# Moving the transposed mixing matrix to another PSUM bank and re-gating the TensorE transposes in a pipelined two-layer graph kernel

A Trainium2 kernel in raw Bass, reviewed for correctness before it was run.

## The reference

~~~python
import numpy as np
import jax
import jax.numpy as jnp
def _softmax(x, axis=-1):
    return jax.nn.softmax(x, axis=axis)
def _gelu(x):
    return jax.nn.gelu(x, approximate=True)
def _silu(x):
    return jax.nn.silu(x)
def _sigmoid(x):
    return jax.nn.sigmoid(x)
def _layernorm(x, axis=-1, eps=1e-05):
    m = jnp.mean(x, axis=axis, keepdims=True)
    v = jnp.var(x, axis=axis, keepdims=True)
    return (x - m) / jnp.sqrt(v + eps)
def _scatter_add(tgt, idx, src, axis=0):
    return tgt.at[idx].add(src)
def _segment_sum(src, seg, n):
    return jax.ops.segment_sum(src, seg, n)
kernel_name = 'mk_adj_resnorm_d2_adj_r2_678535'
def setup_inputs(seed: int=0):
    np.random.seed(seed)
    _w = jnp.asarray
    def _rec_inputs():
        import jax
        import jax.numpy as jnp
        _gk = jax.random.key(seed)
        x = -9.229e-05 + 0.9999 * jax.random.normal(jax.random.fold_in(_gk, 1), (128, 64, 512), jnp.float32)
        _a = jax.random.bernoulli(jax.random.fold_in(_gk, 2), 0.0625, (64, 64))
        _a = jnp.logical_or(_a, jnp.swapaxes(_a, -1, -2))
        _a = jnp.logical_or(_a, jnp.eye(64, dtype=bool))
        _af = _a.astype(jnp.float32)
        adj = _af
        return (x, adj)
    x, adj = _rec_inputs()
    def _L0_gnn_setup():
        import jax, jax.numpy as jnp
        import numpy as np
        DIM = 199
        K_HOP = 3
        def _khop_support(n, k):
            A = np.eye(n, dtype=np.float64)
            idx = np.arange(n)
            A[idx, (idx + 1) % n] = 1.0
            A[(idx + 1) % n, idx] = 1.0
            S = np.linalg.matrix_power(A, k)
            return (S > 0).astype(np.float32)
        key = jax.random.key(seed)
        kx, kk = jax.random.split(key)
        batch, n, f = (128, DIM, 512)
        x = jax.random.normal(kx, (batch, n, f), dtype=jnp.float32)
        support = jnp.asarray(_khop_support(n, K_HOP))
        limit = float(np.sqrt(6.0 / (n + n)))
        kernel = jax.random.uniform(kk, (n, n), minval=-limit, maxval=limit, dtype=jnp.float32)
        bias = jnp.zeros((f,), dtype=jnp.float32)
        return {'x': x, 'support': support, 'kernel': kernel, 'bias': bias}
    _L0_gnn_all = _L0_gnn_setup()
    _L0_gnn_in = {k: v for k, v in _L0_gnn_all.items() if k in ('bias',)}
    del _L0_gnn_all
    def _L1_gnn_setup():
        import jax, jax.numpy as jnp
        import numpy as np
        EPS = 1e-08
        def _row_stochastic_causal(A, causal_mask):
            A = A * causal_mask
            deg = jnp.maximum(A.sum(axis=-1, keepdims=True), EPS)
            return A / deg
        key = jax.random.key(seed)
        k = jax.random.split(key, 5)
        B, N, D = (4, 1024, 512)
        s = 1.0 / np.sqrt(D)
        h = jax.random.normal(k[0], (B, N, D), dtype=jnp.float32)
        W_lang = jax.random.normal(k[1], (D, D), dtype=jnp.float32) * s
        W_grav = jax.random.normal(k[2], (D, D), dtype=jnp.float32) * s
        W_V = jax.random.normal(k[3], (D, D), dtype=jnp.float32) * s
        W_O = jax.random.normal(k[4], (D, D), dtype=jnp.float32) * s
        causal_mask = jnp.tril(jnp.ones((N, N), dtype=jnp.float32))
        gate_logit = jnp.zeros((), jnp.float32)
        log_sigma = jnp.zeros((), jnp.float32)
        return {'h': h, 'causal_mask': causal_mask, 'W_lang': W_lang, 'W_grav': W_grav, 'W_V': W_V, 'W_O': W_O, 'gate_logit': gate_logit, 'log_sigma': log_sigma}
    _L1_gnn_all = _L1_gnn_setup()
    _L1_gnn_in = {k: v for k, v in _L1_gnn_all.items() if k in ('W_lang', 'W_grav', 'W_V', 'W_O', 'gate_logit', 'log_sigma')}
    del _L1_gnn_all
    return {'x': x, 'adj': adj, 'L0_gnn_bias': _L0_gnn_in['bias'], 'L1_gnn_W_lang': _L1_gnn_in['W_lang'], 'L1_gnn_W_grav': _L1_gnn_in['W_grav'], 'L1_gnn_W_V': _L1_gnn_in['W_V'], 'L1_gnn_W_O': _L1_gnn_in['W_O'], 'L1_gnn_gate_logit': _L1_gnn_in['gate_logit'], 'L1_gnn_log_sigma': _L1_gnn_in['log_sigma']}
def reference(x, adj, L0_gnn_bias, L1_gnn_W_lang, L1_gnn_W_grav, L1_gnn_W_V, L1_gnn_W_O, L1_gnn_gate_logit, L1_gnn_log_sigma):
    import jax
    import jax.numpy as jnp
    def _L0_gnn_ref(x, support, kernel, bias):
        import jax, jax.numpy as jnp
        import numpy as np
        DIM = 199
        K_HOP = 3
        def _khop_support(n, k):
            A = np.eye(n, dtype=np.float64)
            idx = np.arange(n)
            A[idx, (idx + 1) % n] = 1.0
            A[(idx + 1) % n, idx] = 1.0
            S = np.linalg.matrix_power(A, k)
            return (S > 0).astype(np.float32)
        W = support * kernel
        out = jnp.einsum('bnf,nm->bmf', x, W)
        out = out + bias
        return out
    def _L1_gnn_ref(h, causal_mask, W_lang, W_grav, W_V, W_O, gate_logit, log_sigma):
        import jax, jax.numpy as jnp
        import numpy as np
        EPS = 1e-08
        def _row_stochastic_causal(A, causal_mask):
            A = A * causal_mask
            deg = jnp.maximum(A.sum(axis=-1, keepdims=True), EPS)
            return A / deg
        z_l = jnp.einsum('bnd,ed->bne', h, W_lang)
        z_g = jnp.einsum('bnd,ed->bne', h, W_grav)
        v = jnp.einsum('bnd,ed->bne', h, W_V)
        N = h.shape[-2]
        not_eye = 1.0 - jnp.eye(N, dtype=h.dtype)
        zn = z_l / jnp.maximum(jnp.linalg.norm(z_l, axis=-1, keepdims=True), EPS)
        A_l = jnp.maximum(jnp.einsum('bnd,bmd->bnm', zn, zn), 0.0) * not_eye
        sq = jnp.sum(z_g * z_g, axis=-1, keepdims=True)
        d2 = jnp.maximum(sq + jnp.swapaxes(sq, -1, -2) - 2.0 * jnp.einsum('bnd,bmd->bnm', z_g, z_g), 0.0)
        sigma = jnp.exp(log_sigma)
        A_g = jnp.exp(-d2 / (2.0 * sigma * sigma)) * not_eye
        K_l = _row_stochastic_causal(A_l, causal_mask)
        K_g = _row_stochastic_causal(A_g, causal_mask)
        w_l = jax.nn.sigmoid(gate_logit)
        K = w_l * K_l + (1.0 - w_l) * K_g
        out = jnp.einsum('bnm,bmd->bnd', K, v)
        return jnp.einsum('bnd,ed->bne', out, W_O)
    x = _layernorm(x + _L0_gnn_ref(x, adj, adj, L0_gnn_bias), axis=-1)
    x = _layernorm(x + _L1_gnn_ref(x, adj, L1_gnn_W_lang, L1_gnn_W_grav, L1_gnn_W_V, L1_gnn_W_O, L1_gnn_gate_logit, L1_gnn_log_sigma), axis=-1)
    return x
_drawn_inputs = setup_inputs
def setup_inputs(seed=0):
    import zlib
    import numpy as np
    out = dict(_drawn_inputs(seed))
    spreads = {'L0_gnn_bias': (0.0, 0.1)}
    factors = {}
    for name, (base, spread) in spreads.items():
        noise = np.random.default_rng([zlib.crc32(name.encode()), seed]).standard_normal(out[name].shape)
        drawn = base * np.exp(spread * noise) if base else spread * noise
        out[name] = jnp.asarray(drawn.astype(out[name].dtype))
    for name, factor in factors.items():
        out[name] = (out[name] * factor).astype(out[name].dtype)
    return out
~~~

## The kernel before

This version deadlocked:

~~~text
DeadlockException: Deadlock detected!
simulate(): machine quiescent with 52 timeline(s) still parked — deadlock:
  core 0 I-2204: parked on SemWait { wait: SyncWait { sync_type: semaphore, id: 132, ant_name: Some("proj_done"), wait_mode: sem_ge_imm, wait_value: Some(17), wait_reg: None }, receive_overhead_ns: 8 }
  core 0 I-2206: parked on DeviceAcquire { device: Engine { engine: Activation, component: WAIT_STAGE }, role: OTHER, parts: DeviceParts { mask: 65535, mode: 0 } }
  core 0 I-2207: parked on DeviceAcquire { device: Engine { engine: Activation, component: WAIT_STAGE }, role: OTHER, parts: DeviceParts { mask: 65535, mode: 0 } }
  core 0 I-2209: parked on DeviceAcquire { device: Engine { engine: Activation, component: WAIT_STAGE }, role: OTHER, parts: DeviceParts { mask: 65535, mode: 0 } }
  core 0 I-2211: parked on DeviceAcquire { device: Engine { engine: Activation, component: WAIT_STAGE }, role: OTHER, parts: DeviceParts { mask: 65535, mode: 0 } }
  core 0 I-2213: parked on DeviceAcquire { device: Engine { engine: Activation, component: WAIT_STAGE }, role: OTHER, parts: DeviceParts { mask: 65535, mode: 0 } }
  core 0 I-2215: parked on DeviceAcquire { device: Engine { engine: Activation, component: WAIT_STAGE }, role: OTHER, parts: DeviceParts { mask: 65535, mode: 0 } }
  core 0 I-2217: parked on DeviceAcquire { device: Engine { engine: Activation, component: WAIT_STAGE }, role: OTHER, parts: DeviceParts { mask: 65535, mode: 0 } }
[cut]
~~~

~~~python
import concourse.bass as bass
from concourse import mybir
from contextlib import ExitStack
def bass_two_layer_graph_resnorm(
    nc: bass.Bass,
    x: bass.AP,
    adj: bass.AP,
    bias: bass.AP,
    w_lang: bass.AP,
    w_grav: bass.AP,
    w_v: bass.AP,
    w_o: bass.AP,
    gate_logit: bass.AP,
    log_sigma: bass.AP,
    out: bass.AP,
):
    fp32 = mybir.dt.float32
    fp32r = mybir.dt.float32r
    ALU = mybir.AluOpType
    ACT = mybir.ActivationFunctionType
    B, N, D = x.shape
    R = 128
    NP = 4
    NG = B * N // (R * NP)
    DC = D // R
    GT = NP * R
    LN_EPS = 1e-5
    EPS = 1e-8
    L, G = 0, 1
    NBLK = DC * (DC + 1) // 2
    ROW_AT = [i * DC - i * (i - 1) // 2 for i in range(DC)]
    PROJ = [(L, 3), (L, 0), (L, 2), (L, 1), (G, 3), (G, 0), (G, 2), (G, 1)] + [("u", p) for p in range(NP)]
    NPROJ = len(PROJ)
    NRING = 3
    NSETUP = 2 * DC + 2 * DC
    assert NG % 2 == 0 and NPROJ % NRING == 0
    x_v = x.rearrange("(g p b) n f -> g (b n) p f", p=NP, b=2)
    out_v = out.rearrange("(g p b) n f -> g (b n) p f", p=NP, b=2)
    ctx = ExitStack()
    with ctx:
        def sb(name, shape, dt=fp32):
            return ctx.enter_context(nc.sbuf_tensor(name, shape, dt))
        def pb(name):
            return ctx.enter_context(nc.psum_tensor(name, [R, 512], fp32))
        def sem(name):
            return ctx.enter_context(nc.semaphore(name))
        ident = sb("ident", [R, R])
        off_diag = sb("off_diag", [R, R])
        adj_bd = sb("adj_bd", [R, R])
        mask = sb("mask", [R, R])
        mix = sb("mix", [R, R])
        mix_hi = sb("mix_hi", [R, R], fp32r)
        mix_lo = sb("mix_lo", [R, R], fp32r)
        bias_bc = sb("bias_bc", [R, D])
        gates = sb("gates", [R, 2])
        gate_e = sb("gate_e", [R, 2])
        gate_t = sb("gate_t", [R, 4])
        neg_inv = sb("neg_inv", [R, 1])
        mixw = sb("mixw", [R, 4])
        pow_half = sb("pow_half", [R, 4])
        T_hi = [sb(f"T_hi{s}", [R, NBLK, R], fp32r) for s in (L, G)]
        T_lo = [sb(f"T_lo{s}", [R, NBLK, R], fp32r) for s in (L, G)]
        M_hi = sb("M_hi", [R, DC, D], fp32r)
        M_lo = sb("M_lo", [R, DC, D], fp32r)
        x_sb = sb("x_sb", [R, NP, D])
        x_hi = sb("x_hi", [R, NP, D], fp32r)
        x_lo = sb("x_lo", [R, NP, D], fp32r)
        y_sb = sb("y_sb", [R, 2, D])
        h_sb = [sb(f"h_sb{i}", [R, NP, D]) for i in range(2)]
        hT_hi = [sb(f"hT_hi{i}", [R, DC, GT], fp32r) for i in range(2)]
        hT_lo = [sb(f"hT_lo{i}", [R, DC, GT], fp32r) for i in range(2)]
        yT_hi = sb("yT_hi", [R, DC, 2, GT], fp32r)
        yT_lo = sb("yT_lo", [R, DC, 2, GT], fp32r)
        u_hi = sb("u_hi", [R, NP, D], fp32r)
        u_lo = sb("u_lo", [R, NP, D], fp32r)
        P_sb = [sb(f"P_sb{q}", [R, 2, 2, R]) for q in range(2)]
        diag_scr = sb("diag_scr", [R, 4, R])
        S2 = sb("S2", [R, 2, 2, R])
        X0 = sb("X0", [R, 2, R])
        X_l = sb("X_l", [R, 2, R])
        negd = sb("negd", [R, 2, R])
        E_g = sb("E_g", [R, 2, R])
        X_g = sb("X_g", [R, 2, R])
        K_l = sb("K_l", [R, 2, R])
        K_sb = sb("K_sb", [R, 2, R])
        KT_hi = sb("KT_hi", [R, 2, R], fp32r)
        KT_lo = sb("KT_lo", [R, 2, R], fp32r)
        sq = [sb(f"sq{q}", [R, 2, 2]) for q in range(2)]
        sq_floor = [sb(f"sq_floor{q}", [R, 2, 2]) for q in range(2)]
        norms = [sb(f"norms{q}", [R, 2, 2]) for q in range(2)]
        exp_bias = [sb(f"exp_bias{q}", [R, 2]) for q in range(2)]
        floors = [sb(f"floors{q}", [R, 4]) for q in range(2)]
        sums = sb("sums", [R, 4])
        dens = sb("dens", [R, 4])
        recs = sb("recs", [R, 4])
        coef = sb("coef", [R, 4])
        y_bn = sb("y_bn", [R, NP, 6])
        y_mv = sb("y_mv", [R, NP, 2])
        y_ve = sb("y_ve", [R, NP])
        y_rs = sb("y_rs", [R, NP])
        y_nb = sb("y_nb", [R, NP])
        z_bn = sb("z_bn", [R, NP, 6])
        z_mv = sb("z_mv", [R, NP, 2])
        z_ve = sb("z_ve", [R, NP])
        z_rs = sb("z_rs", [R, NP])
        z_nb = sb("z_nb", [R, NP])
        z_sb = sb("z_sb", [R, 2, D])
        o_sb = sb("o_sb", [R, NP, D])
        w_raw = [sb("w_raw", [R, DC, D]), o_sb, h_sb[1]]
        yT_w = [t[:, :, :, :].rearrange("p a s t -> p (a s t)") for t in (yT_hi, yT_lo)]
        def half(view, k):
            return view[:, k * DC * D:(k + 1) * DC * D].rearrange("p (c d) -> p c d", c=DC)
        W_hi = [half(yT_w[0], 0), half(yT_w[0], 1), u_hi[:, :, :], hT_hi[1][:, :, :]]
        W_lo = [half(yT_w[1], 0), half(yT_w[1], 1), u_lo[:, :, :], hT_lo[1][:, :, :]]
        ring = [pb(f"ring{i}") for i in range(NRING)]
        bank_x = pb("bank_x")
        bank_k = pb("bank_k")
        bank_p = pb("bank_p")
        bank_pt = pb("bank_pt")
        bank_r = pb("bank_r")
        p_ps = bank_p[:, :].rearrange("r (p s c) -> r p s c", p=2, s=2)
        pt_ps = bank_pt[:, :].rearrange("r (p s c) -> r p s c", p=2, s=2)
        row_ps = bank_r[:, :].rearrange("r (s p c) -> r s p c", p=2, s=2)
        kt_ps = bank_r[:, 0:2 * R].rearrange("r (p c) -> r p c", p=2)
        w_loaded = [sem(f"w_loaded{i}") for i in range(4)]
        adj_zeroed = sem("adj_zeroed")
        adj_loaded = sem("adj_loaded")
        bias_loaded = sem("bias_loaded")
        gates_loaded = sem("gates_loaded")
        ident_ready = sem("ident_ready")
        pow_ready = sem("pow_ready")
        mix_steps = sem("mix_steps")
        gate_exp = sem("gate_exp")
        gate_steps = sem("gate_steps")
        w_hi_done = sem("w_hi_done")
        w_lo_done = sem("w_lo_done")
        setup_done = sem("setup_done")
        setup_hi = sem("setup_hi")
        setup_split = sem("setup_split")
        x_loaded = sem("x_loaded")
        x_hi_done = sem("x_hi_done")
        x_lo_done = sem("x_lo_done")
        l0_done = sem("l0_done")
        y_added = sem("y_added")
        y_counted = sem("y_counted")
        y_stats = sem("y_stats")
        y_ve_done = sem("y_ve_done")
        y_rs_done = sem("y_rs_done")
        y_scale = sem("y_scale")
        h_ready = sem("h_ready")
        hT_done = sem("hT_done")
        hT_hi_done = sem("hT_hi_done")
        hT_split = sem("hT_split")
        proj_done = sem("proj_done")
        proj_hi = sem("proj_hi")
        proj_split = sem("proj_split")
        gram_done = sem("gram_done")
        p_copied = sem("p_copied")
        sq_done = sem("sq_done")
        floor_done = sem("floor_done")
        norm_done = sem("norm_done")
        cols_ready = sem("cols_ready")
        pt_done = sem("pt_done")
        rows_done = sem("rows_done")
        s2_done = sem("s2_done")
        x0_done = sem("x0_done")
        xl_done = sem("xl_done")
        negd_done = sem("negd_done")
        exp_done = sem("exp_done")
        xg_done = sem("xg_done")
        dens_done = sem("dens_done")
        recs_done = sem("recs_done")
        coef_done = sem("coef_done")
        kl_done = sem("kl_done")
        k_done = sem("k_done")
        kt_done = sem("kt_done")
        kt_hi_done = sem("kt_hi_done")
        kt_split = sem("kt_split")
        ku_done = sem("ku_done")
        z_added = sem("z_added")
        z_counted = sem("z_counted")
        z_stats = sem("z_stats")
        z_ve_done = sem("z_ve_done")
        z_rs_done = sem("z_rs_done")
        z_scale = sem("z_scale")
        o_ready = sem("o_ready")
        stored = [sem(f"stored{p}") for p in range(NP)]
        block = ctx.enter_context(nc.Block())
        def parts(hi, lo, hi2, lo2):
            return [(hi, hi2), (hi, lo2), (lo, hi2)]
        def settle(engine):
            engine.nop(nofuse=True)
        @block.sync
        def _(sp):
            sp.wait_ge(adj_zeroed, 1)
            for b in range(2):
                s = slice(b * N, (b + 1) * N)
                sp.dma_start(adj_bd[s, s], adj).then_inc(adj_loaded, 16)
            sp.dma_start(x_sb[:, :, :], x_v[0]).then_inc(x_loaded, 16)
            for i, w in enumerate((w_lang, w_grav, w_v)):
                sp.dma_start(w_raw[i][:, :, :], w.rearrange("(c p) d -> p c d", p=R)).then_inc(w_loaded[i], 16)
            sp.dma_start(bias_bc[:, :], bias.partition_broadcast(R)).then_inc(bias_loaded, 16)
            sp.dma_start(gates[:, 0:1], gate_logit.partition_broadcast(R)).then_inc(gates_loaded, 16)
            sp.dma_start(gates[:, 1:2], log_sigma.partition_broadcast(R)).then_inc(gates_loaded, 16)
            sp.wait_ge(x_lo_done, NP)
            sp.dma_start(x_sb[:, :, :], x_v[1]).then_inc(x_loaded, 16)
            sp.wait_ge(w_lo_done, 1)
            sp.dma_start(w_raw[0][:, :, :], w_o.rearrange("(c p) d -> p c d", p=R)).then_inc(w_loaded[3], 16)
            def load(g):
                sp.wait_ge(x_lo_done, NP * g)
                sp.dma_start(x_sb[:, :, :], x_v[g]).then_inc(x_loaded, 16)
            def store(g):
                for p in range(NP):
                    sp.wait_ge(o_ready, NP * g + p + 1)
                    sp.dma_start(out_v[g][:, p, :], o_sb[:, p, :]).then_inc(stored[p], 16)
            load(2)
            with sp.Fori(1, NG - 2, 1) as g:
                store(g - 1)
                load(g + 2)
            store(NG - 3)
            store(NG - 2)
            store(NG - 1)
            for p in range(NP):
                sp.wait_ge(stored[p], 16 * NG)
        @block.tensor
        def _(pe):
            def layer0(g, p):
                pe.wait_ge(x_lo_done, NP * g + p + 1)
                if p:
                    pe.wait_ge(y_added, NP * g + p)
                for n, (w, r) in enumerate(parts(mix_hi, mix_lo, x_hi, x_lo)):
                    last = pe.matmul(bank_x[:, :], w[:, :], r[:, p, :], start=n == 0, stop=n == 2)
                last.then_inc(l0_done, 1)
            def transpose_h(g, par, p):
                pe.wait_ge(h_ready, NP * g + p + 1)
                if p >= 2:
                    pe.wait_ge(hT_split, NP * g + p - 1)
                elif p == 0:
                    pe.wait_ge(y_added, NP * g + NP)
                bank = (bank_x, bank_k)[p % 2]
                for c in range(DC):
                    last = pe.transpose(bank[:, c * R:(c + 1) * R], h_sb[par][:, p, c * R:(c + 1) * R], ident[:, :])
                last.then_inc(hT_done, 1)
            def project(g, par, k):
                kind, j = PROJ[k]
                if k == 0:
                    pe.wait_ge(hT_split, NP * g + NP)
                if isinstance(g, int) and g == 0 and k < NRING:
                    pe.wait_ge(setup_split, NSETUP)
                else:
                    pe.wait_ge(proj_split, NPROJ * g + k - NRING + 1)
                bank = ring[k % NRING]
                if kind == "u":
                    s = slice(j * R, (j + 1) * R)
                    terms = [(a[:, i, s], b[:, i, :]) for i in range(DC)
                             for a, b in parts(hT_hi[par], hT_lo[par], M_hi, M_lo)]
                else:
                    terms = [(a[:, ROW_AT[i] + j - i, :], b[:, i, :]) for i in range(j + 1)
                             for a, b in parts(T_hi[kind], T_lo[kind], hT_hi[par], hT_lo[par])]
                for n, (a, b) in enumerate(terms):
                    last = pe.matmul(bank[:, :], a, b, start=n == 0, stop=n == len(terms) - 1)
                last.then_inc(proj_done, 1)
            def gram(g, par, q):
                pe.wait_ge(proj_split, NPROJ * g + 2 * DC)
                if not (isinstance(g, int) and g == 0 and q == 0):
                    pe.wait_ge(p_copied, 2 * g + q)
                for pp in range(2):
                    s = slice((2 * q + pp) * R, (2 * q + pp + 1) * R)
                    terms = [(a[:, i, s], b[:, i, :, s]) for i in range(DC)
                             for a, b in parts(hT_hi[par], hT_lo[par], yT_hi, yT_lo)]
                    for n, (a, b) in enumerate(terms):
                        last = pe.matmul(p_ps[:, pp, :, :], a, b, start=n == 0, stop=n == len(terms) - 1)
                last.then_inc(gram_done, 1)
            def transpose_p(g, q):
                d = 2 * g + q
                pe.wait_ge(p_copied, d + 1)
                if not (isinstance(g, int) and g == 0 and q == 0):
                    pe.wait_ge(s2_done, d)
                for pp in range(2):
                    for s in (L, G):
                        last = pe.transpose(pt_ps[:, pp, s, :], P_sb[q][:, pp, s, :], ident[:, :])
                last.then_inc(pt_done, 1)
                pe.wait_ge(cols_ready, d + 1)
                if not (isinstance(g, int) and g == 0 and q == 0):
                    pe.wait_ge(kt_split, d)
                for s, col in ((L, norms[q][:, 1, :]), (G, sq[q][:, G, :])):
                    for pp in range(2):
                        last = pe.transpose(row_ps[:, s, pp, :], col[:, pp:pp + 1].to_broadcast([R, R]), ident[:, :])
                last.then_inc(rows_done, 1)
            def transpose_k(g, q):
                pe.wait_ge(k_done, 2 * g + q + 1)
                for pp in range(2):
                    last = pe.transpose(kt_ps[:, pp, :], K_sb[:, pp, :], ident[:, :])
                last.then_inc(kt_done, 1)
            def apply_k(g, p):
                pe.wait_ge(kt_split, 2 * g + p // 2 + 1)
                pe.wait_ge(proj_split, NPROJ * g + 2 * DC + p + 1)
                if p:
                    pe.wait_ge(z_added, NP * g + p)
                for n, (a, b) in enumerate(parts(KT_hi, KT_lo, u_hi, u_lo)):
                    last = pe.matmul(bank_k[:, :], a[:, p % 2, :], b[:, p, :], start=n == 0, stop=n == 2)
                last.then_inc(ku_done, 1)
            def step(g, par, tail=True, ahead=True):
                project(g, par, 0)
                if tail:
                    transpose_p(g - 1, 0)
                project(g, par, 1)
                project(g, par, 2)
                project(g, par, 3)
                if tail:
                    transpose_p(g - 1, 1)
                project(g, par, 4)
                if tail:
                    transpose_k(g - 1, 0)
                project(g, par, 5)
                project(g, par, 6)
                if tail:
                    apply_k(g - 1, 0)
                    apply_k(g - 1, 1)
                if ahead:
                    layer0(g + 1, 0)
                project(g, par, 7)
                if tail:
                    transpose_k(g - 1, 1)
                if ahead:
                    layer0(g + 1, 1)
                project(g, par, 8)
                if tail:
                    apply_k(g - 1, 2)
                    apply_k(g - 1, 3)
                if ahead:
                    layer0(g + 1, 2)
                project(g, par, 9)
                if ahead:
                    layer0(g + 1, 3)
                gram(g, par, 0)
                project(g, par, 10)
                if ahead:
                    transpose_h(g + 1, 1 - par, 0)
                    if tail:
                        pe.wait_ge(z_added, NP * g)
                    transpose_h(g + 1, 1 - par, 1)
                project(g, par, 11)
                if ahead:
                    transpose_h(g + 1, 1 - par, 2)
                    transpose_h(g + 1, 1 - par, 3)
                gram(g, par, 1)
            pe.wait_ge(mix_steps, 6)
            for p in range(NP):
                layer0(0, p)
            at = 0
            def setup(shape_cols, terms):
                nonlocal at
                if at >= NRING:
                    pe.wait_ge(setup_split, at - NRING + 1)
                for n, (a, b) in enumerate(terms):
                    last = pe.matmul(ring[at % NRING][:, 0:shape_cols], a, b, start=n == 0, stop=n == len(terms) - 1)
                last.then_inc(setup_done, 1)
                at += 1
            for s in (L, G):
                pe.wait_ge(w_lo_done, s + 1)
                for i in range(DC):
                    setup(D - i * R, [(a[:, e, i * R:(i + 1) * R], b[:, e, i * R:D]) for e in range(DC)
                                      for a, b in parts(W_hi[s], W_lo[s], W_hi[s], W_lo[s])])
            for p in range(NP):
                transpose_h(0, 0, p)
            pe.wait_ge(w_loaded[3], 16)
            for e in range(DC):
                pe.wait_ge(setup_split, at - NRING + 1)
                for f in range(DC):
                    last = pe.transpose(ring[at % NRING][:, f * R:(f + 1) * R],
                                        w_raw[0][:, f, e * R:(e + 1) * R], ident[:, :])
                last.then_inc(setup_done, 1)
                at += 1
            pe.wait_ge(w_lo_done, 3)
            pe.wait_ge(setup_split, at)
            for i in range(DC):
                setup(D, [(a[:, e, i * R:(i + 1) * R], b[:, e, :]) for e in range(DC)
                          for a, b in parts(W_hi[2], W_lo[2], W_hi[3], W_lo[3])])
            step(0, 0, tail=False)
            step(1, 1)
            with pe.Fori(2, NG - 2, 2) as g:
                step(g, 0)
                step(g + 1, 1)
            step(NG - 2, 0)
            step(NG - 1, 1, ahead=False)
            transpose_p(NG - 1, 0)
            transpose_p(NG - 1, 1)
            transpose_k(NG - 1, 0)
            apply_k(NG - 1, 0)
            apply_k(NG - 1, 1)
            transpose_k(NG - 1, 1)
            apply_k(NG - 1, 2)
            apply_k(NG - 1, 3)
        def proj_dst(k, which):
            kind, j = PROJ[k]
            if kind == "u":
                return (u_hi, u_lo)[which][:, j, :]
            return (yT_hi, yT_lo)[which][:, j, kind, :]
        @block.scalar
        def _(act):
            def copy(dst, src, scale=1.0):
                return act.activation(dst, src, ACT.Copy, scale=scale)
            def split_x(g, c):
                if c == 0:
                    act.wait_ge(x_loaded, 16 * (g + 1))
                    if not (isinstance(g, int) and g == 0):
                        act.wait_ge(l0_done, NP * g)
                s = slice(2 * c, 2 * c + 2)
                copy(x_hi[:, s, :], x_sb[:, s, :]).then_inc(x_hi_done, 1)
            def normalise_h(g, par, p):
                act.wait_ge(y_scale, NP * g + p + 1)
                act.activation(h_sb[par][:, p, :], y_sb[:, p % 2, :], ACT.Identity, scale=y_rs[:, p:p + 1],
                               bias=y_nb[:, p:p + 1]).then_inc(h_ready, 1)
            def hi_hT(g, par, p):
                act.wait_ge(hT_done, NP * g + p + 1)
                bank = (bank_x, bank_k)[p % 2]
                copy(hT_hi[par][:, :, p * R:(p + 1) * R],
                     bank[:, :].rearrange("p (c r) -> p c r", c=DC)).then_inc(hT_hi_done, 1)
            def hi_proj(g, k):
                act.wait_ge(proj_done, NPROJ * g + k + 1)
                copy(proj_dst(k, 0), ring[k % NRING][:, :]).then_inc(proj_hi, 1)
            def copy_p(g, q):
                act.wait_ge(gram_done, 2 * g + q + 1)
                if not (isinstance(g, int) and g == 0):
                    act.wait_ge(s2_done, 2 * g + q - 1)
                copy(P_sb[q][:, :, :, :], p_ps).then_inc(p_copied, 1)
            def exp_g(g, q):
                act.wait_ge(negd_done, 2 * g + q + 1)
                for pp in range(2):
                    last = act.activation(E_g[:, pp, :], negd[:, pp, :], ACT.Exp, scale=neg_inv[:, 0:1],
                                          bias=exp_bias[q][:, pp:pp + 1])
                last.then_inc(exp_done, 1)
            def hi_kt(g, q):
                act.wait_ge(kt_done, 2 * g + q + 1)
                copy(KT_hi[:, :, :], kt_ps).then_inc(kt_hi_done, 1)
            def normalise_out(g, p):
                act.wait_ge(z_scale, NP * g + p + 1)
                if not (isinstance(g, int) and g == 0):
                    act.wait_ge(stored[p], 16 * g)
                act.activation(o_sb[:, p, :], z_sb[:, p % 2, :], ACT.Identity, scale=z_rs[:, p:p + 1],
                               bias=z_nb[:, p:p + 1]).then_inc(o_ready, 1)
            def step(g, par, tail=True, ahead=True, ahead2=True):
                hi_proj(g, 0)
                hi_proj(g, 1)
                if tail:
                    exp_g(g - 1, 0)
                hi_proj(g, 2)
                hi_proj(g, 3)
                hi_proj(g, 4)
                if tail:
                    exp_g(g - 1, 1)
                    hi_kt(g - 1, 0)
                hi_proj(g, 5)
                hi_proj(g, 6)
                if tail:
                    normalise_out(g - 1, 0)
                hi_proj(g, 7)
                if tail:
                    normalise_out(g - 1, 1)
                    hi_kt(g - 1, 1)
                if ahead:
                    normalise_h(g + 1, 1 - par, 0)
                hi_proj(g, 8)
                if ahead:
                    normalise_h(g + 1, 1 - par, 1)
                if tail:
                    normalise_out(g - 1, 2)
                    normalise_out(g - 1, 3)
                if ahead:
                    normalise_h(g + 1, 1 - par, 2)
                hi_proj(g, 9)
                if ahead:
                    normalise_h(g + 1, 1 - par, 3)
                copy_p(g, 0)
                if ahead2:
                    split_x(g + 2, 0)
                hi_proj(g, 10)
                if ahead:
                    hi_hT(g + 1, 1 - par, 0)
                    hi_hT(g + 1, 1 - par, 1)
                if ahead2:
                    split_x(g + 2, 1)
                hi_proj(g, 11)
                if ahead:
                    hi_hT(g + 1, 1 - par, 2)
                    hi_hT(g + 1, 1 - par, 3)
                copy_p(g, 1)
            act.wait_ge(mix_steps, 4)
            copy(mix_hi[:, :], mix[:, :]).then_inc(mix_steps, 1)
            split_x(0, 0)
            split_x(0, 1)
            act.wait_ge(gates_loaded, 32)
            act.activation(gate_e[:, 0:1], gates[:, 0:1], ACT.Exp, scale=-1.0)
            act.activation(gate_e[:, 1:2], gates[:, 1:2], ACT.Exp).then_inc(gate_exp, 1)
            for i in range(2):
                act.wait_ge(w_loaded[i], 16)
                copy(W_hi[i], w_raw[i][:, :, :]).then_inc(w_hi_done, 1)
            for p in range(NP):
                normalise_h(0, 0, p)
            act.wait_ge(w_loaded[2], 16)
            copy(W_hi[2], w_raw[2][:, :, :]).then_inc(w_hi_done, 1)
            at = 0
            for s in (L, G):
                for i in range(DC):
                    act.wait_ge(setup_done, at + 1)
                    bank = ring[at % NRING]
                    last = copy(T_hi[s][:, ROW_AT[i], :], bank[:, 0:R])
                    if i < DC - 1:
                        last = copy(T_hi[s][:, ROW_AT[i] + 1:ROW_AT[i] + DC - i, :],
                                    bank[:, R:D - i * R].rearrange("p (b c) -> p b c", c=R), scale=2.0)
                    last.then_inc(setup_hi, 1)
                    at += 1
            for p in range(NP):
                hi_hT(0, 0, p)
            for dst in (W_hi[3], M_hi[:, :, :]):
                for i in range(DC):
                    act.wait_ge(setup_done, at + 1)
                    copy(dst[:, i, :], ring[at % NRING][:, :]).then_inc(setup_hi, 1)
                    at += 1
            split_x(1, 0)
            split_x(1, 1)
            step(0, 0, tail=False)
            step(1, 1)
            with act.Fori(2, NG - 2, 2) as g:
                step(g, 0)
                step(g + 1, 1)
            step(NG - 2, 0, ahead2=False)
            step(NG - 1, 1, ahead=False, ahead2=False)
            exp_g(NG - 1, 0)
            exp_g(NG - 1, 1)
            hi_kt(NG - 1, 0)
            normalise_out(NG - 1, 0)
            hi_kt(NG - 1, 1)
            normalise_out(NG - 1, 1)
            normalise_out(NG - 1, 2)
            normalise_out(NG - 1, 3)
        @block.vector
        def _(dve):
            def add_y(g, p):
                dve.wait_ge(l0_done, NP * g + p + 1)
                if not (isinstance(g, int) and g == 0 and p < 2):
                    dve.wait_ge(h_ready, NP * g + p - 1)
                dve.tensor_tensor(y_sb[:, p % 2, :], bank_x[:, :], bias_bc[:, :], ALU.add).then_inc(y_added, 1)
                dve.wait_ge(y_added, NP * g + p + 1)
                dve.bn_stats(y_bn[:, p, :], y_sb[:, p % 2, :]).then_inc(y_counted, 1)
                dve.wait_ge(y_counted, NP * g + p + 1)
                settle(dve)
                dve.bn_aggr(y_mv[:, p, :], y_bn[:, p, :]).then_inc(y_stats, 1)
            def lo_hT(g, par, p):
                dve.wait_ge(hT_hi_done, NP * g + p + 1)
                bank = (bank_x, bank_k)[p % 2]
                s = slice(p * R, (p + 1) * R)
                dve.tensor_tensor(hT_lo[par][:, :, s], bank[:, :].rearrange("p (c r) -> p c r", c=DC),
                                  hT_hi[par][:, :, s], ALU.subtract).then_inc(hT_split, 1)
            def lo_proj(g, k):
                dve.wait_ge(proj_hi, NPROJ * g + k + 1)
                dve.tensor_tensor(proj_dst(k, 1), ring[k % NRING][:, :], proj_dst(k, 0),
                                  ALU.subtract).then_inc(proj_split, 1)
            def diagonals(g, q):
                dve.wait_ge(p_copied, 2 * g + q + 1)
                for pp in range(2):
                    for s in (L, G):
                        last = dve.tensor_tensor_reduce(
                            out=diag_scr[:, 2 * pp + s, :], in0=P_sb[q][:, pp, s, :], in1=ident[:, :], scale=1.0,
                            scalar=0.0, op0=ALU.mult, op1=ALU.add, accum_out=sq[q][:, s, pp:pp + 1])
                last.then_inc(sq_done, 1)
            def similarities(g, q):
                d = 2 * g + q
                dve.wait_ge(pt_done, d + 1)
                dve.tensor_tensor(S2[:, :, :, :], pt_ps, P_sb[q][:, :, :, :], ALU.add).then_inc(s2_done, 1)
                dve.wait_ge(rows_done, d + 1)
                dve.wait_ge(s2_done, d + 1)
                dve.scalar_tensor_tensor(negd[:, :, :], S2[:, :, G, :], -1.0, row_ps[:, G, :, :], ALU.mult,
                                         ALU.add).then_inc(negd_done, 1)
                dve.scalar_tensor_tensor(X0[:, :, :], S2[:, :, L, :], 0.0, row_ps[:, L, :, :], ALU.max,
                                         ALU.mult).then_inc(x0_done, 1)
                dve.wait_ge(x0_done, d + 1)
                for pp in range(2):
                    last = dve.tensor_tensor_reduce(
                        out=X_l[:, pp, :], in0=X0[:, pp, :], in1=mask[:, :], scale=1.0, scalar=0.0,
                        op0=ALU.mult, op1=ALU.add, accum_out=sums[:, pp:pp + 1])
                last.then_inc(xl_done, 1)
            def coefficients(g, q):
                d = 2 * g + q
                dve.wait_ge(exp_done, d + 1)
                for pp in range(2):
                    last = dve.scalar_tensor_tensor(X_g[:, pp, :], E_g[:, pp, :], 1.0, mask[:, :], ALU.min, ALU.mult,
                                                    accum_out=sums[:, 2 + pp:3 + pp])
                last.then_inc(xg_done, 1)
                dve.wait_ge(xg_done, d + 1)
                dve.wait_ge(xl_done, d + 1)
                dve.tensor_tensor(dens[:, :], sums[:, :], floors[q][:, :], ALU.max).then_inc(dens_done, 1)
                dve.wait_ge(dens_done, d + 1)
                dve.reciprocal(recs[:, :], dens[:, :]).then_inc(recs_done, 1)
                dve.wait_ge(recs_done, d + 1)
                dve.tensor_tensor(coef[:, :], recs[:, :], mixw[:, :], ALU.mult).then_inc(coef_done, 1)
            def combine(g, q):
                dve.wait_ge(coef_done, 2 * g + q + 1)
                dve.wait_ge(kl_done, 2 * g + q + 1)
                for pp in range(2):
                    last = dve.scalar_tensor_tensor(K_sb[:, pp, :], X_g[:, pp, :], coef[:, 2 + pp:3 + pp],
                                                    K_l[:, pp, :], ALU.mult, ALU.add)
                last.then_inc(k_done, 1)
            def lo_kt(g, q):
                dve.wait_ge(kt_hi_done, 2 * g + q + 1)
                dve.tensor_tensor(KT_lo[:, :, :], kt_ps, KT_hi[:, :, :], ALU.subtract).then_inc(kt_split, 1)
            def add_z(g, par, p):
                t = NP * g + p
                dve.wait_ge(ku_done, t + 1)
                if not (isinstance(g, int) and g == 0 and p < 2):
                    dve.wait_ge(o_ready, t - 1)
                dve.tensor_tensor(z_sb[:, p % 2, :], bank_k[:, :], h_sb[par][:, p, :], ALU.add).then_inc(z_added, 1)
                dve.wait_ge(z_added, t + 1)
                dve.bn_stats(z_bn[:, p, :], z_sb[:, p % 2, :]).then_inc(z_counted, 1)
                dve.wait_ge(z_counted, t + 1)
                settle(dve)
                dve.bn_aggr(z_mv[:, p, :], z_bn[:, p, :]).then_inc(z_stats, 1)
            def step(g, par, tail=True, ahead=True):
                if tail:
                    diagonals(g - 1, 1)
                lo_proj(g, 0)
                if tail:
                    similarities(g - 1, 0)
                lo_proj(g, 1)
                lo_proj(g, 2)
                if tail:
                    coefficients(g - 1, 0)
                lo_proj(g, 3)
                if tail:
                    combine(g - 1, 0)
                    similarities(g - 1, 1)
                lo_proj(g, 4)
                if tail:
                    coefficients(g - 1, 1)
                    lo_kt(g - 1, 0)
                lo_proj(g, 5)
                if tail:
                    combine(g - 1, 1)
                lo_proj(g, 6)
                if tail:
                    add_z(g - 1, 1 - par, 0)
                    add_z(g - 1, 1 - par, 1)
                if ahead:
                    add_y(g + 1, 0)
                lo_proj(g, 7)
                if tail:
                    lo_kt(g - 1, 1)
                if ahead:
                    add_y(g + 1, 1)
                lo_proj(g, 8)
                if tail:
                    add_z(g - 1, 1 - par, 2)
                    add_z(g - 1, 1 - par, 3)
                if ahead:
                    add_y(g + 1, 2)
                lo_proj(g, 9)
                if ahead:
                    add_y(g + 1, 3)
                diagonals(g, 0)
                lo_proj(g, 10)
                if ahead:
                    lo_hT(g + 1, 1 - par, 0)
                    lo_hT(g + 1, 1 - par, 1)
                lo_proj(g, 11)
                if ahead:
                    lo_hT(g + 1, 1 - par, 2)
                    lo_hT(g + 1, 1 - par, 3)
            dve.wait_ge(ident_ready, 2)
            dve.tensor_scalar(off_diag[:, :], ident[:, :], -1.0, 1.0, ALU.mult, ALU.add).then_inc(mix_steps, 1)
            dve.wait_ge(adj_loaded, 32)
            dve.tensor_tensor(mix[:, :], adj_bd[:, :], adj_bd[:, :], ALU.mult).then_inc(mix_steps, 1)
            dve.wait_ge(mix_steps, 2)
            dve.tensor_tensor(mix[:, :], mix[:, :], ident[:, :], ALU.add).then_inc(mix_steps, 1)
            dve.tensor_tensor(mask[:, :], adj_bd[:, :], off_diag[:, :], ALU.mult).then_inc(mix_steps, 1)
            dve.wait_ge(mix_steps, 5)
            dve.tensor_tensor(mix_lo[:, :], mix[:, :], mix_hi[:, :], ALU.subtract).then_inc(mix_steps, 1)
            dve.wait_ge(gate_exp, 1)
            dve.tensor_scalar(gate_t[:, 0:1], gate_e[:, 0:1], 1.0, None, ALU.add)
            dve.scalar_tensor_tensor(gate_t[:, 1:2], gate_e[:, 1:2], -2.0, gate_e[:, 1:2], ALU.mult,
                                     ALU.mult).then_inc(gate_steps, 1)
            dve.wait_ge(gate_steps, 1)
            dve.reciprocal(gate_t[:, 2:4], gate_t[:, 0:2]).then_inc(gate_steps, 1)
            dve.wait_ge(gate_steps, 2)
            dve.tensor_copy(neg_inv[:, :], gate_t[:, 3:4])
            dve.tensor_copy(mixw[:, 0:2], gate_t[:, 2:3].to_broadcast([R, 2]))
            dve.tensor_scalar(mixw[:, 2:4], gate_t[:, 2:3].to_broadcast([R, 2]), -1.0, 1.0, ALU.mult,
                              ALU.add).then_inc(gate_steps, 1)
            dve.wait_ge(gate_steps, 3)
            dve.wait_ge(bias_loaded, 16)
            for p in range(2):
                add_y(0, p)
            for i in range(2):
                dve.wait_ge(w_hi_done, i + 1)
                dve.tensor_tensor(W_lo[i], w_raw[i][:, :, :], W_hi[i], ALU.subtract).then_inc(w_lo_done, 1)
            for p in range(2, NP):
                add_y(0, p)
            dve.wait_ge(w_hi_done, 3)
            dve.tensor_tensor(W_lo[2], w_raw[2][:, :, :], W_hi[2], ALU.subtract).then_inc(w_lo_done, 1)
            at = 0
            for s in (L, G):
                for i in range(DC):
                    dve.wait_ge(setup_hi, at + 1)
                    bank = ring[at % NRING]
                    first = ROW_AT[i]
                    last = dve.tensor_tensor(T_lo[s][:, first, :], bank[:, 0:R], T_hi[s][:, first, :], ALU.subtract)
                    if i < DC - 1:
                        b = slice(first + 1, first + DC - i)
                        last = dve.scalar_tensor_tensor(
                            T_lo[s][:, b, :], bank[:, R:D - i * R].rearrange("p (b c) -> p b c", c=R), 2.0,
                            T_hi[s][:, b, :], ALU.mult, ALU.subtract)
                    last.then_inc(setup_split, 1)
                    at += 1
            for p in range(NP):
                lo_hT(0, 0, p)
            for hi, lo in ((W_hi[3], W_lo[3]), (M_hi[:, :, :], M_lo[:, :, :])):
                for i in range(DC):
                    dve.wait_ge(setup_hi, at + 1)
                    dve.tensor_tensor(lo[:, i, :], ring[at % NRING][:, :], hi[:, i, :],
                                      ALU.subtract).then_inc(setup_split, 1)
                    at += 1
            step(0, 0, tail=False)
            step(1, 1)
            with dve.Fori(2, NG - 2, 2) as g:
                step(g, 0)
                step(g + 1, 1)
            step(NG - 2, 0)
            step(NG - 1, 1, ahead=False)
            diagonals(NG - 1, 1)
            similarities(NG - 1, 0)
            coefficients(NG - 1, 0)
            combine(NG - 1, 0)
            similarities(NG - 1, 1)
            coefficients(NG - 1, 1)
            lo_kt(NG - 1, 0)
            combine(NG - 1, 1)
            add_z(NG - 1, 1, 0)
            add_z(NG - 1, 1, 1)
            lo_kt(NG - 1, 1)
            add_z(NG - 1, 1, 2)
            add_z(NG - 1, 1, 3)
        @block.gpsimd
        def _(pool):
            def split_x(g, p):
                pool.wait_ge(x_hi_done, 2 * g + p // 2 + 1)
                pool.tensor_tensor(x_lo[:, p, :], x_sb[:, p, :], x_hi[:, p, :], ALU.subtract).then_inc(x_lo_done, 1)
            def scale_of(stats, ve_done, rs_done, scale, mv, ve, rs, nb, t, p):
                pool.wait_ge(stats, t + 1)
                settle(pool)
                pool.tensor_scalar(ve[:, p:p + 1], mv[:, p, 1:2], LN_EPS, None, ALU.add).then_inc(ve_done, 1)
                pool.wait_ge(ve_done, t + 1)
                pool.tensor_tensor(rs[:, p:p + 1], ve[:, p:p + 1], pow_half[:, 2:3], ALU.pow).then_inc(rs_done, 1)
                pool.wait_ge(rs_done, t + 1)
                settle(pool)
                pool.tensor_scalar(nb[:, p:p + 1], mv[:, p, 0:1], rs[:, p:p + 1], -1.0, ALU.mult,
                                   ALU.mult).then_inc(scale, 1)
            def scale_y(g, p):
                scale_of(y_stats, y_ve_done, y_rs_done, y_scale, y_mv, y_ve, y_rs, y_nb, NP * g + p, p)
            def scale_z(g, p):
                scale_of(z_stats, z_ve_done, z_rs_done, z_scale, z_mv, z_ve, z_rs, z_nb, NP * g + p, p)
            def columns(g, q):
                d = 2 * g + q
                pool.wait_ge(sq_done, d + 1)
                settle(pool)
                for c in range(2):
                    last = pool.tensor_scalar(sq_floor[q][:, c, :], sq[q][:, L, :], EPS * EPS, None, ALU.max)
                last.then_inc(floor_done, 1)
                pool.tensor_scalar(exp_bias[q][:, :], sq[q][:, G, :], neg_inv[:, 0:1], None, ALU.mult)
                pool.wait_ge(floor_done, d + 1)
                pool.tensor_tensor(norms[q][:, :, :], sq_floor[q][:, :, :],
                                   pow_half[:, :].rearrange("r (a b) -> r a b", a=2), ALU.pow).then_inc(norm_done, 1)
                pool.wait_ge(norm_done, d + 1)
                settle(pool)
                pool.tensor_scalar(floors[q][:, 0:2], norms[q][:, 0, :], 2 * EPS, None, ALU.mult).then_inc(cols_ready, 1)
            def scale_l(g, q):
                pool.wait_ge(coef_done, 2 * g + q + 1)
                settle(pool)
                for pp in range(2):
                    last = pool.tensor_scalar(K_l[:, pp, :], X_l[:, pp, :], coef[:, pp:pp + 1], None, ALU.mult)
                last.then_inc(kl_done, 1)
            def step(g, tail=True, ahead=True, ahead2=True):
                if tail:
                    columns(g - 1, 1)
                    scale_l(g - 1, 0)
                    scale_l(g - 1, 1)
                    scale_z(g - 1, 0)
                    scale_z(g - 1, 1)
                if ahead:
                    scale_y(g + 1, 0)
                    scale_y(g + 1, 1)
                if tail:
                    scale_z(g - 1, 2)
                    scale_z(g - 1, 3)
                if ahead:
                    scale_y(g + 1, 2)
                    scale_y(g + 1, 3)
                columns(g, 0)
                if ahead2:
                    for p in range(NP):
                        split_x(g + 2, p)
            pool.memset(adj_bd[:, :], 0.0).then_inc(adj_zeroed, 1)
            pool.memset(ident[:, :], 0.0).then_inc(ident_ready, 1)
            pool.wait_ge(ident_ready, 1)
            pool.affine_select(out=ident[:, :], in_=ident[:, :], compare_op=ALU.not_equal, fill=1.0, base=0,
                               pattern=[[-1, R]], channel_multiplier=1).then_inc(ident_ready, 1)
            pool.memset(pow_half[:, 0:2], 0.5)
            pool.memset(pow_half[:, 2:4], -0.5)
            pool.memset(floors[0][:, 2:4], EPS)
            pool.memset(floors[1][:, 2:4], EPS).then_inc(pow_ready, 1)
            pool.wait_ge(pow_ready, 1)
            for p in range(NP):
                split_x(0, p)
            for p in range(NP):
                scale_y(0, p)
            pool.wait_ge(gate_steps, 3)
            for p in range(NP):
                split_x(1, p)
            step(0, tail=False)
            step(1)
            with pool.Fori(2, NG - 2, 1) as g:
                step(g)
            step(NG - 2, ahead2=False)
            step(NG - 1, ahead=False, ahead2=False)
            columns(NG - 1, 1)
            scale_l(NG - 1, 0)
            scale_l(NG - 1, 1)
            for p in range(NP):
                scale_z(NG - 1, p)
_INS = ['x', 'adj', 'L0_gnn_bias', 'L1_gnn_W_lang', 'L1_gnn_W_grav', 'L1_gnn_W_V', 'L1_gnn_W_O', 'L1_gnn_gate_logit',
        'L1_gnn_log_sigma']
_OUTS = [((128, 64, 512), 'float32')]
def kernel(**inputs):
    import numpy as _np
    import concourse.bacc as _bacc
    from concourse import mybir as _mybir
    from concourse.bass_utils import run_bass_kernel_spmd as _run
    nc = _bacc.Bacc("TRN2", target_bir_lowering=False, num_devices=1)
    arrays, args = {}, []
    for name in _INS:
        a = _np.ascontiguousarray(inputs[name])
        arrays[f"in_{name}_dram"] = a
        args.append(nc.dram_tensor(f"in_{name}_dram", a.shape, _mybir.dt.from_np(a.dtype), kind="ExternalInput").ap())
    for i, (shape, dtype) in enumerate(_OUTS):
        dt = _mybir.dt.from_np(_np.dtype(dtype))
        args.append(nc.dram_tensor(f"out_{i}_dram", shape, dt, kind="ExternalOutput").ap())
    bass_two_layer_graph_resnorm(nc, *args)
    r = _run(nc, [arrays], core_ids=[0])
    got = tuple(r.results[0][f"out_{i}_dram"] for i in range(len(_OUTS)))
    return got[0]
~~~

## The change

The kernel pipelines sixteen groups of four 128-row tiles. While group g is projected, TensorE also runs the attention tail of group g-1: transposed Gram halves, row broadcasts, the transposed mixing matrix and its product. The earlier version held `kt_ps` in the row-broadcast bank, so the second `transpose_p` of a group waited for a `kt_split` that TensorE would only enable later. The change puts `kt_ps` in `bank_pt`, leaves `bank_r` to the row broadcasts alone, and re-gates both banks with `s2_done`, `x0_done` and `kt_split` so that no wait points forward in TensorE's own stream.

~~~diff
--- before.py
+++ after.py
@@ -120,9 +120,9 @@
         bank_r = pb("bank_r")
         p_ps = bank_p[:, :].rearrange("r (p s c) -> r p s c", p=2, s=2)
         pt_ps = bank_pt[:, :].rearrange("r (p s c) -> r p s c", p=2, s=2)
         row_ps = bank_r[:, :].rearrange("r (s p c) -> r s p c", p=2, s=2)
-        kt_ps = bank_r[:, 0:2 * R].rearrange("r (p c) -> r p c", p=2)
+        kt_ps = bank_pt[:, 0:2 * R].rearrange("r (p c) -> r p c", p=2)
         w_loaded = [sem(f"w_loaded{i}") for i in range(4)]
         adj_zeroed = sem("adj_zeroed")
         adj_loaded = sem("adj_loaded")
         bias_loaded = sem("bias_loaded")
@@ -273,23 +273,28 @@
                 last.then_inc(gram_done, 1)
             def transpose_p(g, q):
                 d = 2 * g + q
                 pe.wait_ge(p_copied, d + 1)
-                if not (isinstance(g, int) and g == 0 and q == 0):
+                if q:
                     pe.wait_ge(s2_done, d)
+                elif not (isinstance(g, int) and g == 0):
+                    pe.wait_ge(kt_split, d)
                 for pp in range(2):
                     for s in (L, G):
                         last = pe.transpose(pt_ps[:, pp, s, :], P_sb[q][:, pp, s, :], ident[:, :])
                 last.then_inc(pt_done, 1)
                 pe.wait_ge(cols_ready, d + 1)
                 if not (isinstance(g, int) and g == 0 and q == 0):
-                    pe.wait_ge(kt_split, d)
+                    pe.wait_ge(x0_done, d)
                 for s, col in ((L, norms[q][:, 1, :]), (G, sq[q][:, G, :])):
                     for pp in range(2):
                         last = pe.transpose(row_ps[:, s, pp, :], col[:, pp:pp + 1].to_broadcast([R, R]), ident[:, :])
                 last.then_inc(rows_done, 1)
             def transpose_k(g, q):
                 pe.wait_ge(k_done, 2 * g + q + 1)
+                pe.wait_ge(s2_done, 2 * g + 2)
+                if q:
+                    pe.wait_ge(kt_split, 2 * g + 1)
                 for pp in range(2):
                     last = pe.transpose(kt_ps[:, pp, :], K_sb[:, pp, :], ident[:, :])
                 last.then_inc(kt_done, 1)
             def apply_k(g, p):
~~~

## The check

The check is the build for the chip, then a run in the instruction-level simulator with its race detector on. The run must end, and the outputs must be finite and agree with the reference within bounds. The ways it can end:

A. it passes
B. a data race: two accesses to the same memory (SBUF, PSUM or DRAM) that nothing orders, a PSUM bank conflict among them
C. a semaphore race: a wait that different increments can meet, or an increment or clear that is not ordered with a wait and can change what the wait sees
D. deadlock or hang: instructions wait on each other for ever, whether the build finds the cycle, the simulator stops, or the run times out
E. NaN or inf turns up in an output or on the way
F. wrong values: finite, but they differ from the reference by more than the check allows
G. a read of memory that was never written or still holds another tile's data, or an access out of bounds
H. the build refuses the kernel: no space, an operand or instruction that the hardware rules do not allow, or a check of the builder such as low-precision accumulation
I. the chip stops the program with an error

## The review, before the run

Geometry: B·N = 8192, so NG = 16, with 12 projections per group. PSUM is three ring banks plus x, k, p, pt and r, which makes eight.

**bank_pt (highest risk).** TensorE's order for group h is `transpose_p(h,0)`, `transpose_p(h,1)`, `transpose_k(h,0)`, `transpose_k(h,1)`.
- `transpose_p(h,0)` waits `kt_split >= 2h`. That covers `lo_kt(h-1,1)`, which itself follows `hi_kt` through `kt_hi_done`. At h = 0 the bank is fresh.
- `transpose_p(h,1)` waits `s2_done >= 2h+1`, so the first S2 read is over.
- `transpose_k(h,0)` waits `s2_done >= 2h+2`, so the second S2 read is over.
- `transpose_k(h,1)` waits `kt_split >= 2h+1`.

Every write follows the last ScalarE or VectorE read, so there is no bank conflict.

**bank_r.** Only the row broadcasts use it now. Its readers are `negd` and then `X0`, in VectorE order, and `pe.wait_ge(x0_done, d)` covers both. `x0_done` rises once per `similarities`, so d means all earlier ones.

**Deadlock, step g with h = g-1.**
- `transpose_p(h,1)` sits after project 3. It needs `s2_done` and `x0_done` of (h,0), which VectorE produces right after `lo_proj(g,0)`. It also needs `cols_ready >= 2h+2`, from `diagonals(h,1)` at the head of the VectorE step.
- `transpose_k(h,0)` sits after project 4. `k_done` needs `lo_proj` 0–3, `exp_g(h,0)` and `scale_l(h,0)`, none of which needs project 5. Its second wait needs `similarities(h,1)`, whose `pt_done` TensorE has already raised.
- `lo_kt(h,0)` needs `exp_g(h,1)` and `hi_kt(h,0)`. Both follow `hi_proj` 4 on ScalarE, and project 4 is already issued.
- `apply_k(h,1)` needs `add_z(h,0)` after `lo_proj` 6, and project 6 precedes it.
- `transpose_k(h,1)` needs `combine(h,1)`, which comes before `lo_proj` 6.
- The drain after the loop has the same order on TensorE and VectorE. `s2_done` reaches 2·16 = 32, exactly what `transpose_k(15,·)` asks.

No cycle remains.

**Single-buffered tail tiles, with (h,1) starting before (h,0) is finished.**
- `negd`: rewritten after `coefficients(h,0)` waited `exp_done`.
- `X_l` and `coef`: `combine(h,0)` waits `kl_done` before `similarities(h,1)`.
- `E_g`: `exp_g(h,1)` waits for a `negd` that follows the `X_g` read in VectorE order.
- `K_l`: the second `scale_l` waits a `coef_done` issued after `combine(h,0)`.
- `K_sb`: `combine(h,1)` follows `lo_kt(h,0)`, hence `kt_done`.
- `KT_hi/lo`: rewritten after `transpose_k(h,1)`, which TensorE issues after `apply_k(h,0)` and `apply_k(h,1)` and after the `kt_split` wait.
- `P_sb`, `sq`, `norms`, `floors`: two copies by q. `copy_p` waits `s2_done >= 2g+q-1`, and the other rewrites chain through `sq_done`.

**Other banks.** `bank_k` in the drain deserves a look. `step(NG-1, ahead=False)` skips the `z_added` wait, and `apply_k(15,0)` has none. Its `kt_split >= 31` comes from a VectorE instruction after `add_z(14,3)`, so the order holds. `bank_x`, `bank_p` and the ring keep their gates.

**Semaphores.** The re-used ones each have one incrementing engine. `mix_steps` is shared by VectorE and ScalarE but strictly alternates (4, 5, 6). `x_loaded` and `stored[p]` never have two DMAs in flight.

**Shapes and numerics.** `kt_ps` keeps shape [128, 2, 128], in columns 0–255 of a 512-column bank. VectorE still reads only one PSUM operand per instruction. The algebra holds: P + Pᵀ = 2G with P's diagonal equal to G's. The factor 2·nᵢ cancels against `2 * EPS` floors, and `min(E, 1)` equals clamping d2 at 0. The hi/lo split keeps close to fp32 accuracy.

**Build.** No new operands; the new wait values have the same form as the existing ones.

Least trust: the part after the old stopping point (`transpose_k`, `apply_k`, `normalise_out`, the dynamic loops), since the earlier run never reached it. Read line by line, it holds.

A 0.83, B 0.06, C 0.02, D 0.04, E 0.01, F 0.02, G 0.01, H 0.01, I 0.00

Forecast: A

## The result

The version failed with a data race.

~~~text
RaceCondition: Single-core race (core 0)
WRITE(diag_scr) without proper synchronization with prior op WRITE(diag_scr) which is DVE instruction #1353, but this WRITE is only synchronized with DVE instructions through #1351.
Prior Instruction I-3737 : DVE TENSOR_TENSOR_REDUCE wait:S[p_copied]>=31 out=[dt.float32@diag_scr_set:[[512, 128], [1, 128]], dt.float32@sq0_set:[[4, 128], [1, 1]]] in=[dt.float32@P_sb0_set:[[512, 128], [1, 128]], dt.float32@ident_set:[[128, 128], [1, 128]], 0, 1] isa_opcode=174 verify=True op_name=TENSOR_TENSOR_REDUCE rd1_en=True subdim=0 shape=CustomDveShape.TTSS imm2=0.0 row=1 perf_max=0 stateful=False 
Current Instruction I-3746 : DVE TENSOR_TENSOR_REDUCE wait:S[p_copied]>=32 out=[dt.float32@diag_scr_set:[[512, 128], [1, 128]], dt.float32@sq1_set:[[4, 128], [1, 1]]] in=[dt.float32@P_sb1_set:[[512, 128], [1, 128]], dt.float32@ident_set:[[128, 128], [1, 128]], 0, 1] isa_opcode=174 verify=True op_name=TENSOR_TENSOR_REDUCE rd1_en=True subdim=0 shape=CustomDveShape.TTSS imm2=0.0 row=1 perf_max=0 stateful=False 
~~~

## The repair

A later version passed the same check. Against the failing version:

~~~diff
--- before.py
+++ after.py
@@ -564,6 +564,8 @@
                                   ALU.subtract).then_inc(proj_split, 1)
             def diagonals(g, q):
                 dve.wait_ge(p_copied, 2 * g + q + 1)
+                if q:
+                    dve.wait_ge(sq_done, 2 * g + q)
                 for pp in range(2):
                     for s in (L, G):
                         last = dve.tensor_tensor_reduce(
~~~

## Why

**The fault.** `diag_scr` is one buffer, `sb("diag_scr", [R, 4, R])`, with no copy per q. Both calls of `diagonals` for a group write the same four slices through `out=diag_scr[:, 2 * pp + s, :]`. The only wait in `diagonals` is `dve.wait_ge(p_copied, 2 * g + q + 1)`, which concerns the input `P_sb[q]`. Nothing in it says that the earlier VectorE writes of `diag_scr` have finished, and the detector does not accept program order on one engine for that.

**Which calls.** The waits `p_copied>=31` and `p_copied>=32` are 2·15+0+1 and 2·15+1+1, so the calls are `diagonals(15, 0)` and `diagonals(15, 1)`. Giving each wait one number, the sequence from I-3737 is four reductions (3737–3740), wait, `lo_proj` 10 (3742), wait, `lo_proj` 11 (3744), wait, 3746. Each reported instruction is therefore the first reduction of its call, and both write slice 0.

**What the second call knows.** `p_copied` reaches 32 in ScalarE's `copy_p(15, 1)`.
- Through TensorE, `project(15, 11)` waited `proj_split` ≥ 180+11−3+1 = 189, which is `lo_proj(15, 8)`.
- Through ScalarE, `normalise_out(14, 3)` waited `z_scale` ≥ 60. That leads through `scale_z` to the `bn_aggr` of `add_z(14, 3)`.

After that `bn_aggr`, VectorE issues `lo_proj(15, 9)` and then the first reduction. This fits "through #1351" against #1353, if `bn_aggr` is #1351. The tool does not print which instruction #1351 is.

**Why only the last group.** In trips with `ahead`, `transpose_h(g + 1, …, 3)` waits `hT_split` ≥ 4(g+1)+2. That counts `lo_hT(g+1, 1)`, which VectorE issues after `diagonals(g, 0)`. `hi_hT` of tile 3 waits for that transpose and precedes `copy_p(g, 1)`, so `p_copied` carries the order. `step(NG - 1, 1, ahead=False)` drops all of those calls, and the accidental chain with them.

**The change under review** does not touch `diagonals`. The same unordered rewrite was already in the earlier version's code; its run stopped at `proj_done` ≥ 17, in group 1.

**The repair.** For q = 1 it adds `dve.wait_ge(sq_done, 2 * g + q)`, here 31. `sq_done` rises once per call, on the last of the four reductions, so 31 means `diagonals(15, 0)` is complete. The increment is earlier in the same stream, so the wait cannot deadlock. In trips with `ahead` the `hT_split` chain already gives this order. The q = 0 call needs no new wait: `similarities(g-1, 1)` waits `rows_done`, and TensorE raised that after `cols_ready`, which follows `sq_done`.

This is real ordering and not a silenced check, although no output depends on it. All repair lines serve this fault. The later version passed with nothing else altered, so the bank move and its gates met the check as written.

## On a chip

Probably no harm: the code never reads `diag_scr`, and the values that matter go to the separate `sq0` and `sq1`, so either order of the two writes leaves the output the same. This rests on the code; no run on a chip is shown.

## The review in hindsight

The review gave B 0.06 and forecast A. The step that went wrong is the reuse list: "`P_sb`, `sq`, `norms`, `floors`: two copies by q." It names `P_sb` and `sq`, an input and the useful result of `diagonals`, but leaves out `diag_scr`, the `out=` of the same instruction, which has one copy. Every tile on the list has a later reader; a scratch tile with no reader is not on it, and write-after-write on one engine is not argued.

The review also noticed the right edge and applied it to one buffer only: "`step(NG-1, ahead=False)` skips the `z_added` wait" was followed for `bank_k`. Asking the same of every buffer reused across that step would have shown that `hi_hT`, `transpose_h` and `lo_hT` vanish there. `diagonals(15, 0)` and `diagonals(15, 1)` are then separated only by `lo_proj` 10 and 11, whose waits cover VectorE's stream no later than the `bn_aggr` of `add_z(14, 3)`, before `diagonals(15, 0)`.

Its work on `bank_pt`, `bank_r` and the deadlock order was sound: the later version passed with those lines unchanged. The warning about code past the old stopping point pointed at the right region, though its list did not include `diagonals`.

## What to carry to other kernels

List every tile an instruction writes, throwaway `out=` scratch included, and find the semaphore that orders each rewrite; here the detector did not accept program order on VectorE. In a software pipeline, redo that check for the peeled first and last steps, because a buffer may be ordered only through calls that `ahead=False` removes. When a change clears a deadlock, treat all code behind the old stopping point as unchecked, including lines the change does not touch.
